# A change to a kernel

A Trainium2 kernel in raw Bass. Each change is traced through the code before it is run; then its result is given, and at the end why.

## The inputs

From the reference program:

~~~python
kernel_name = 'mk_sandwich_d2_jaxref_r8_a6b464'
~~~

The reference program's inputs, by name, type and shape:

~~~text
L0_attn_x: float32 [8, 256, 256]
L0_attn_Wq: float32 [256, 256]
L0_attn_Wk: float32 [256, 256]
L0_attn_Wv: float32 [256, 256]
L0_attn_Wo: float32 [256, 256]
L0_ffn_Wr: float32 [64, 256]
L0_ffn_router_bias: float32 [64]
L0_ffn_affinity: float32 [64, 4]
L0_ffn_te_W1: float32 [128, 256]
L0_ffn_te_b1: float32 [128]
L0_ffn_te_W2: float32 [4, 128]
L0_ffn_te_b2: float32 [4]
L0_ffn_Wg: float32 [64, 256, 64]
L0_ffn_Wu: float32 [64, 256, 64]
L0_ffn_Wd: float32 [64, 64, 256]
L0_ffn_Sg: float32 [2, 256, 256]
L0_ffn_Su: float32 [2, 256, 256]
L0_ffn_Sd: float32 [2, 256, 256]
L1_attn_Wq: float32 [128, 256]
L1_attn_Wk: float32 [128, 256]
L1_attn_Wv: float32 [256, 256]
L1_attn_Wog: float32 [256, 256]
L1_attn_Wig: float32 [8, 256]
L1_attn_big: float32 [8]
L1_attn_Wfg: float32 [8, 256]
L1_attn_bfg: float32 [8]
L1_attn_gamma: float32 [8, 32]
L1_attn_Wout: float32 [256, 256]
L1_ffn_w_gate: float32 [256, 1024]
L1_ffn_w_up: float32 [256, 1024]
L1_ffn_w_down: float32 [1024, 256]
~~~

## The kernel

This version passes the check below. Parts that the changes do not touch are left out, as marked.

~~~python
from contextlib import ExitStack
import numpy as np
import concourse.bass as bass
from concourse import mybir
ALU = mybir.AluOpType
ACT = mybir.ActivationFunctionType
AXX = mybir.AxisListType.X
F32 = mybir.dt.float32
F32R = mybir.dt.float32r
BF16 = mybir.dt.bfloat16
U32 = mybir.dt.uint32
P = 128
NB, T, D = 8, 256, 256
NT = NB * T // P
KC = D // P
NPASS = 2
NU = 2
NUNIT = NPASS * NU
H0, HD0 = 16, 16
H1, QK1, DV1 = 8, 16, 32
E, FE, TOPK, ND = 64, 64, 4, 4
NPAIR = E // 2
NSH = 4
NJ = NPAIR + NSH
RING = 4
BW = 2 * KC * P + D
NI = 8
STEPS = NUNIT * NI
CAP = 15.0
NEG = -3.0e38
LN_EPS, HEAD_EPS = 1e-5, 1e-6
class Chain:
    def __init__(self, eng, sem, base=0):
        self.eng, self.sem, self.base, self.n = eng, sem, base, 0
    def __call__(self, ins):
        self.n += 1
        ins.then_inc(self.sem, 1)
        self.eng.wait_ge(self.sem, self.base + self.n)
def build(nc, io, out):
    ctx = ExitStack()
    with ctx:
        def sb(name, shape, dt=F32):
            return ctx.enter_context(nc.sbuf_tensor(name, shape, dt))
        def sem(name):
            return ctx.enter_context(nc.semaphore(name))
        S = [ctx.enter_context(nc.psum_tensor(f"S{i}", [P, 512], F32)) for i in range(4)]
        T0 = ctx.enter_context(nc.psum_tensor("T0", [P, 512], F32))
        T1 = ctx.enter_context(nc.psum_tensor("T1", [P, 512], F32))
        Z = ctx.enter_context(nc.psum_tensor("Z", [P, 512], F32))
        O = ctx.enter_context(nc.psum_tensor("O", [P, 512], F32))
        TB = [T0, T1]
        x_sb = sb("x_sb", [P, NT, D])
# ... lines 53 to 64 left out
        def views(name, nbytes):
            arena = sb(name, [P, nbytes // 4])
            at = [0]
            def view(shape, dt=F32):
                n = int(np.prod(shape[1:]))
                words = n if dt in (F32, U32) else (n + 1) // 2
                v = arena[0:shape[0], at[0]:at[0] + words]
                at[0] += words
                assert at[0] * 4 <= nbytes, (name, at[0] * 4)
                if dt != F32:
                    v = v.bitcast(dt)
                if len(shape) == 3:
                    v = v.rearrange("p (a b) -> p a b", b=shape[2])
                if len(shape) == 4:
                    v = v.rearrange("p (a b c) -> p a b c", b=shape[2], c=shape[3])
                return v
            def rewind():
                at[0] = 0
            return view, rewind
        view, rewind = views("attn_w", 24 * 1024)
# ... lines 85 to 101 left out
        raw = sb("raw", [P, RING, BW])
        parts = sb("parts", [P, NI * 2 * BW + 4096], F32R)
        wpart = parts[:, 0:4 * BW].rearrange("p (a k w) -> p a k w", a=2, k=2)
        selE = parts[:, 4 * BW:4 * BW + E * FE].rearrange("p (e f) -> p e f", e=E)
        hp = parts[:, NI * 2 * BW:NI * 2 * BW + 2048].rearrange("p (m k t) -> p m k t", m=2, k=2)
        cpart = parts[:, NI * 2 * BW + 2048:]
        lastw = parts[:, 0:NI * 2 * BW].rearrange("p (n k w) -> p n k w", n=NI, k=2)
        hsp = parts[:, NI * 2 * BW:].rearrange("p (k j t) -> p k j t", k=2, j=4)
        te1 = sb("te1", [P, KC, P])
        te_b1 = sb("te_b1", [P, 1])
# ... lines 112 to 114 left out
        rbias = sb("rbias", [P, E])
        lg_all = sb("lg_all", [P, NT, E])
        xmT = sb("xmT", [P, KC, NB])
        view, rewind = views("work", 42 * 1024)
        xn = view([P, 2, D])
        xnT = view([P, KC, T])
        tmp = view([P, 2, D])
        qT = view([P, 4, T])
        kT = view([P, 4, T])
        vpad = view([P, 2, H0, 2 * HD0])
        prob = [view([P, 2, 384]) for _ in range(3)]
        probT = [view([P, 2, 384]) for _ in range(2)]
        negmax = view([P, 2, H0])
        rowsum = view([P, 2, H0])
        zT = view([P, KC, T])
        xn2 = view([P, 2, D])
        xn2T = view([P, KC, T])
        rewind()
        tdx = view([ND, NB, P])
        eye2 = view([P, E])
        lg = view([P, NT, E])
        rsel = view([P, NT, E])
        comb = view([P, NT, E])
        rmask = view([P, NT, E])
        top = view([P, NT, 8])
        topi = view([P, NT, 8], U32)
        topf = view([P, NT, 8])
        rmx = view([P, NT])
        rZ = view([P, NT])
        rS = view([P, NT])
        dom = view([P, NB, E])
        rewind()
        sgl = [view([P, 512]) for _ in range(2)]
        hf = [view([P, 512]) for _ in range(2)]
        tmp2 = view([P, 2, D])
        hb = view([P, 4, 512])
        ab = view([P, 4, 512])
        c1 = view([P, 1, 512], BF16)
        c2 = view([P, 2, 512], BF16)
        c3 = view([P, 3, 512], BF16)
        tally = view([P, 512], BF16)
        rewind()
        view([P, 2, D])
        view([P, KC, T])
        view([P, 2, D])
        q1 = view([P, 2, T])
        k1 = view([P, 2, T])
        v1 = view([P, 2, H1, DV1 + 1])
        eo = view([P, 2, D])
        gi = view([H1, T])
        gf = view([H1, T])
        gls = view([H1, T])
        gF = view([H1, T])
        gm = view([H1, T])
        gA = view([H1, T])
        gG = view([H1, T])
        ones1 = view([H1, T])
        gcol = view([P, 2, H1])
        em = view([P, 2, H1])
        dec = [view([P, 384]) for _ in range(2)]
        wt = [view([P, 384]) for _ in range(2)]
        den = view([P, 2, H1])
        hn = view([P, 2, D])
        hc = view([P, 2, D])
        sq = view([P, 2, D])
        hT = view([P, KC, T])
        mu = view([P, 16])
        hv = view([P, 16])
        xn4 = view([P, 2, D])
        h1T = sb("h1T", [P, NB])
        tl = sb("tl", [NB, ND])
        tm = sb("tm", [NB, 1])
        td = sb("td", [NB, ND])
        names = """x_in w_a w_te w_raw0 w_raw1 w_raw2 w_raw3 w_ffn w_c pool_c const_done vones
            ln_mv ln_rs
            a_xn a_xt a_xtc a_qk a_q a_k a_vps a_v a_sc a_mx a_exp a_pt a_ptc a_pv a_z a_zt a_ztc a_y
            a_norm a_yr a_xn2 a_x2t a_x2c a_xall a_xlo a_xm a_lg a_lgc
# ... lines 192 to 194 left out
            c_sd c_dec c_w c_pv c_hv c_hr c_ho c_hoT c_hoTc c_y c_xn4 c_x4t c_xhi c_xall c_ones
            d_g d_u d_sg d_h d_abs d_cmp d_hs d_hh d_hl d_dn d_x o_out
            turn_v turn_p turn_t ch0 chc0 cha chr chb chc chd chp chpa chpb chpc chpd""".split()
        s = {n: sem(n) for n in names}
        block = ctx.enter_context(nc.Block())
        def hold(eng, name):
            eng.sem_inc(s[name], 1)
        def halves(bank):
            return bank[:].rearrange("p (a b) -> p a b", b=T)
        def bc(ap, shape):
            return ap.to_broadcast(shape)
        @block.sync
        def _(sp):
            sp.dma_start(x_sb[:], io["x"].rearrange("(n p) d -> p n d", p=P)).then_inc(s["x_in"], 16)
            for dst, name in ((wq0, "wq0"), (wk0, "wk0"), (wv0, "wv0"), (wo0, "wo0"), (wr, "wr")):
                sp.dma_start(dst, io[name]).then_inc(s["w_a"], 16)
            for dst, name in ((te1[:], "te1"), (te_b1[:], "te_b1"), (te2[:], "te2"), (aff[:], "aff")):
                sp.dma_start(dst, io[name]).then_inc(s["w_te"], 16)
            sp.dma_start(te_b2[:], io["te_b2"].partition_broadcast(NB)).then_inc(s["w_te"], 16)
            sp.dma_start(rbias[:], io["rbias"].partition_broadcast(P)).then_inc(s["w_te"], 16)
            for dst, name in ((wq1, "wq1"), (wk1, "wk1"), (wv1, "wv1"), (wog1, "wog1"), (wo1, "wo1"),
                              (wig, "wig"), (wfg, "wfg"), (big, "big"), (bfg, "bfg")):
                sp.dma_start(dst, io[name]).then_inc(s["w_c"], 16)
            sp.dma_start(gam, io["gam"].partition_broadcast(P)).then_inc(s["w_c"], 16)
            def blocks(source, n, load):
                for j in range(n):
                    if not (isinstance(load, int) and load + j < RING):
                        sp.wait_ge(s["f_wl"], load + j - RING + 1)
                    sp.dma_start(raw[:, j % RING, :], source[j]).then_inc(s[f"w_raw{j % RING}"], 16)
            blocks(io["moe"], NJ, 0)
            blocks(io["moe"], NJ, NJ)
            for half in range(2):
                sp.wait_ge(s["f_wl"], NPASS * NJ + half * RING)
                sp.dma_start(raw[:], io["ffn"][half * RING:(half + 1) * RING].rearrange("n p w -> p n w")
                             ).then_inc(s["w_ffn"], 16)
            for u in range(NUNIT):
                sp.wait_ge(s["d_x"], u + 1)
                sp.dma_start(out[u * 512:(u + 1) * 512, :].rearrange("(n p) d -> p n d", p=P),
                             x_sb[:, 4 * u:4 * u + 4, :]).then_inc(s["o_out"], 16)
            sp.wait_ge(s["o_out"], 16 * NUNIT)
        @block.gpsimd
        def _(pool):
            ch = Chain(pool, s["pool_c"])
            pool.memset(ident[:], 0.0)
            pool.memset(identb[:], 0.0)
# ... lines 240 to 243 left out
            pool.memset(vpad, 0.0)
            ch(pool.iota(iota[:], [[1, E]], base=0, channel_multiplier=0, allow_small_or_imprecise_dtypes=True))
            for m in (ident, identb):
                pool.affine_select(out=m[:], in_=m[:], compare_op=ALU.not_equal, fill=1.0, base=0,
                                   pattern=[[-1, P]], channel_multiplier=1)
            pool.affine_select(out=mask_ts[:], in_=mask_ts[:], compare_op=ALU.is_ge, fill=NEG, base=0,
                               pattern=[[-1, P]], channel_multiplier=1)
            pool.affine_select(out=mask_st[:], in_=mask_st[:], compare_op=ALU.is_ge, fill=NEG, base=0,
                               pattern=[[1, P]], channel_multiplier=-1)
            pool.affine_select(out=sel1[:], in_=sel1[:], compare_op=ALU.not_equal, fill=1.0, base=0,
                               pattern=[[-1, H1], [0, P]], channel_multiplier=1).then_inc(s["const_done"], 1)
            def ln_event(event, cp):
                pool.wait_ge(s["ln_mv"], event + 1)
                hold(pool, "turn_p")
                cp(pool.tensor_scalar(veps[:], mv[:, :, 1], LN_EPS, None, ALU.add))
                pool.tensor_tensor(rstd[:], veps[:], mhalf[:, 0:2], ALU.pow).then_inc(s["ln_rs"], 1)
            with pool.Fori(0, 3 * NB) as e:
                ln_event(e, Chain(pool, s["chpa"], e))
            cs = Chain(pool, s["chp"])
            pool.wait_ge(s["a_lgc"], NB)
            cs(pool.memset(eye2, 0.0))
            cs(pool.affine_select(out=eye2, in_=eye2, compare_op=ALU.not_equal, fill=1.0,
                                  base=0, pattern=[[-1, E]], channel_multiplier=1))
            pool.affine_select(out=eye2, in_=eye2, compare_op=ALU.not_equal, fill=1.0,
                               base=-E, pattern=[[-1, E]], channel_multiplier=1).then_inc(s["sel_done"], 1)
            with pool.Fori(3 * NB, 3 * NB + NT // 2) as e:
                ln_event(e, Chain(pool, s["chpb"], e - 3 * NB))
            pool.wait_ge(s["f_post"], NPASS + 1)
            pool.memset(v1, 1.0)
            pool.memset(ones1, 1.0).then_inc(s["c_ones"], 1)
            base = 3 * NB + NT // 2
            def head_event(b, cp):
                pool.wait_ge(s["c_hv"], b + 1)
                hold(pool, "turn_p")
                cp(pool.tensor_scalar(hv, hv, 1.0 / DV1, HEAD_EPS, ALU.mult, ALU.add))
                pool.tensor_tensor(hv, hv, mhalf[:], ALU.pow).then_inc(s["c_hr"], 1)
            cp = Chain(pool, s["chpc"])
            ln_event(base, cp)
            ln_event(base + 1, cp)
            head_event(0, cp)
            with pool.Fori(1, NB - 1) as b:
                cp = Chain(pool, s["chpc"], b * 4 - 1)
                for k in range(3):
                    ln_event(base + b * 3 - 1 + k, cp)
                head_event(b, cp)
            cp = Chain(pool, s["chpc"], 4 * NB - 5)
            for k in range(2):
                ln_event(base + 3 * NB - 4 + k, cp)
            head_event(NB - 1, cp)
            for k in range(2):
                ln_event(base + 3 * NB - 2 + k, cp)
            base += 3 * NB
            with pool.Fori(base, base + NT // 2) as e:
                ln_event(e, Chain(pool, s["chpd"], e - base))
        @block.scalar
        def _(act):
            def input_copy(b):
                act.wait_ge(s["a_xt"], b + 1)
                act.activation(xnT, halves(O), ACT.Copy).then_inc(s["a_xtc"], 1)
            def query_copies(b, groups):
                for g in groups:
                    act.wait_ge(s["a_qk"], b * 4 + g + 1)
                    act.activation(qT[:, g, :], S[g][:, 0:T], ACT.Copy, scale=0.25).then_inc(s["a_q"], 1)
            def exponentials(b, u):
                act.wait_ge(s["a_mx"], b * 8 + u + 1)
                if u >= 3:
                    act.wait_ge(s["a_pt"], b * 8 + u - 2)
                for r in range(2):
                    h = 2 * u + r
                    bank = S[2 * (u % 2) + r]
                    act.activation(prob[u % 3][:, r, 0:128], bank[:, 0:128], ACT.Exp, bias=negmax[:, 0, h:h + 1],
                                   accum_out=rowsum[:, 0, h:h + 1])
                    last = act.activation(prob[u % 3][:, r, 128:384], bank[:, 128:384], ACT.Exp,
                                          bias=negmax[:, 1, h:h + 1], accum_out=rowsum[:, 1, h:h + 1])
                last.then_inc(s["a_exp"], 1)
            def next_input_copies(b):
                act.wait_ge(s["a_x2t"], b + 1)
                act.activation(xn2T, halves(O), ACT.Copy).then_inc(s["a_x2c"], 1)
                act.activation(xr[:, 0, :, bass.ds(b * T, T)], halves(O), ACT.Copy).then_inc(s["a_xall"], 1)
            def attention(b, first, last):
                for u in range(8):
                    exponentials(b, u)
                    if u == 2 and not first:
                        next_input_copies(b - 1)
                    if u == 6 and not last:
                        input_copy(b + 1)
                if not last:
                    query_copies(b + 1, range(4))
                act.wait_ge(s["a_pv"], b * 8 + 8)
                act.activation(zT, halves(Z), ACT.Copy).then_inc(s["a_ztc"], 1)
            input_copy(0)
            query_copies(0, range(4))
            attention(0, True, False)
            with act.Fori(1, NB - 1) as b:
                attention(b, False, False)
            attention(NB - 1, False, True)
# ... lines 340 to 347 left out
            def high_weights(load, j):
                act.wait_ge(s[f"w_raw{j % RING}"], 16 * ((load + j) // RING + 1))
                if load + j >= 2:
                    act.wait_ge(s["f_blk"], load + j - 1)
                act.activation(wpart[:, j % 2, 0, :], raw[:, j % RING, :], ACT.Copy).then_inc(s["f_wh"], 1)
            def experts(p):
                for n in range(NU * NJ):
                    j, m = n // NU, n % NU
                    act.wait_ge(s["f_g"], p * NU * NJ + n + 1)
                    if p * NU * NJ + n >= 2:
                        act.wait_ge(s["f_h"], p * NU * NJ + n - 1)
                    act.activation(sgl[m], S[m][:], ACT.Silu).then_inc(s["f_sg"], 1)
                    act.wait_ge(s["f_h"], p * NU * NJ + n + 1)
                    act.activation(hp[:, m, 0, :], hf[m], ACT.Copy).then_inc(s["f_hh"], 1)
                    if m == 0 and p * NJ + j + 1 < NPASS * NJ:
                        high_weights(0, p * NJ + j + 1)
# ... lines 364 to 366 left out
            def input_copy1(b):
                act.wait_ge(s["c_xt"], b + 1)
                act.activation(xnT, halves(T0), ACT.Copy).then_inc(s["c_xtc"], 1)
            def gate_functions(b):
                act.wait_ge(s["c_gt"], b + 1)
                act.activation(gi, T1[0:H1, 0:T], ACT.Tanh, bias=big15, scale=1.0 / CAP)
                act.activation(gf, T1[0:H1, T:2 * T], ACT.Tanh, bias=bfg15, scale=1.0 / CAP).then_inc(s["c_tanh"], 1)
                act.wait_ge(s["c_tanh"], b + 1)
                act.activation(gf, gf, ACT.Exp, scale=-CAP).then_inc(s["c_ef"], 1)
                act.wait_ge(s["c_ef"], b + 1)
                act.activation(gls, gf, ACT.Ln, bias=1.0).then_inc(s["c_ls"], 1)
            def query_copies1(b):
                for g in range(2):
                    act.wait_ge(s["c_qk"], b * 2 + g + 1)
                    act.activation(q1[:, g, :], S[g][:, 0:T], ACT.Copy, scale=0.25).then_inc(s["c_q"], 1)
            def output_gate(b):
                act.wait_ge(s["c_vog"], b + 1)
                act.activation(eo, halves(S[3]), ACT.Exp, scale=-1.0).then_inc(s["c_eo"], 1)
                act.wait_ge(s["c_gcol"], b + 1)
                act.activation(em, T1[:, 16:32].rearrange("p (a b) -> p a b", b=H1), ACT.Exp,
                               scale=-1.0).then_inc(s["c_em"], 1)
            def final_input_copy(b):
                act.wait_ge(s["c_x4t"], b + 1)
                act.activation(xr[:, 0, :, bass.ds(b * T, T)], halves(T0), ACT.Copy).then_inc(s["c_xhi"], 1)
            def last_high_weights(n):
                act.wait_ge(s["w_ffn"], 16 * (n // RING + 1))
                act.activation(lastw[:, n, 0, :], raw[:, n % RING, :], ACT.Copy).then_inc(s["f_wh"], 1)
            def mlstm(b, first, last):
# ... lines 395 to 411 left out
                act.wait_ge(s["c_hoT"], b + 1)
                act.activation(hT, halves(T0), ACT.Copy).then_inc(s["c_hoTc"], 1)
                if not last:
                    output_gate(b + 1)
# ... lines 416 to 425 left out
            def silu(i):
                act.wait_ge(s["d_g"], i + 1)
                if i >= 2:
                    act.wait_ge(s["d_h"], i - 1)
                act.activation(sgl[i % 2], S[i % 2][:], ACT.Silu).then_inc(s["d_sg"], 1)
            def magnitudes(i):
                act.wait_ge(s["d_h"], i + 1)
                if i % 4 == 0 and i:
                    act.wait_ge(s["d_cmp"], i // 4)
                act.activation(ab[:, i % 4, :], hb[:, i % 4, :], ACT.Abs).then_inc(s["d_abs"], 1)
            def high_hidden(i):
                act.wait_ge(s["d_hs"], i + 1)
                if i >= 4:
                    act.wait_ge(s["d_dn"], i - 3)
                act.activation(hsp[:, 0, i % 4, :], hb[:, i % 4, :], ACT.Copy).then_inc(s["d_hh"], 1)
            silu(0)
            for i in range(STEPS + 3):
# ... lines 443 to 451 left out
        def _(pe):
            def transposes(src, bank):
                for t in range(2):
                    for c in range(KC):
                        last = pe.transpose(bank[:, c * T + t * P:c * T + (t + 1) * P], src[:, t, c * P:(c + 1) * P],
                                            ident[:])
                return last
            def project(dst, lhs, rhs, t):
                for c in range(KC):
                    last = pe.matmul(dst, lhs[:, c, t * P:(t + 1) * P], rhs[:, c, :], start=(c == 0), stop=(c == KC - 1))
                return last
# ... lines 463 to 466 left out
            def input_transposes(b):
                pe.wait_ge(s["a_xn"], b + 1)
                transposes(xn, O).then_inc(s["a_xt"], 1)
            def project_qk(b, g):
                if g == 0:
                    pe.wait_ge(s["a_xtc"], b + 1)
                for w, o in ((wq0, 0), (wk0, T)):
                    for c in range(KC):
                        last = pe.matmul(S[g][:, o:o + T], w[:, c, g * P:(g + 1) * P], xnT[:, c, :],
                                         start=(c == 0), stop=(c == KC - 1))
                last.then_inc(s["a_qk"], 1)
            def project_v(b):
                for t in range(2):
                    last = project(O[:, t * D:(t + 1) * D], xnT, wv0, t)
                last.then_inc(s["a_vps"], 1)
# ... lines 482 to 495 left out
            def prob_transposes(b, u, first):
                pe.wait_ge(s["a_norm"], b * 8 + u + 1)
                if u >= 1:
                    pe.wait_ge(s["a_ptc"], b * 8 + u)
                elif not first:
                    pe.wait_ge(s["a_yr"], b)
                for r in range(2):
                    for c in range(3):
                        last = pe.transpose(TB[r][:, c * P:(c + 1) * P], prob[u % 3][:, r, c * P:(c + 1) * P],
                                            ident[:])
                last.then_inc(s["a_pt"], 1)
            def values(b, u):
                pe.wait_ge(s["a_ptc"], b * 8 + u + 1)
                p0, o = 32 * (u % 4), (u // 4) * T
                for r in range(2):
                    h, pt = 2 * u + r, probT[u % 2][:, r, :]
                    pe.matmul(Z[p0:p0 + 32, o:o + T], vpad[:, 0, h, :], pt[:, 0:256], start=(r == 0), stop=True,
                              skip_group_check=True)
                    last = pe.matmul(Z[p0:p0 + 32, o + 128:o + T], vpad[:, 1, h, :], pt[:, 256:384], start=False,
                                     stop=True, skip_group_check=True)
                last.then_inc(s["a_pv"], 1)
            def next_input_transposes(b):
                pe.wait_ge(s["a_xn2"], b + 1)
                transposes(xn2, O).then_inc(s["a_x2t"], 1)
            def router_logits(b):
                pe.wait_ge(s["a_xall"], b + 2)
                for t in range(2):
                    last = project(O[:, t * E:(t + 1) * E], xn2T, wr, t)
                last.then_inc(s["a_lg"], 1)
# ... lines 525 to 588 left out
            ROWS = (T0, T1, Z, O)
            def three(dst, a, b, start, stop):
                pe.matmul(dst, a(0), b(0), start=start, stop=False, skip_group_check=True)
                pe.matmul(dst, a(0), b(1), start=False, stop=False, skip_group_check=True)
                return pe.matmul(dst, a(1), b(0), start=False, stop=stop, skip_group_check=True)
            def gate_up(bank, which, w, tok):
                for c in range(KC):
                    o = (which * KC + c) * P
                    last = three(bank[:], lambda k: w[:, k, o:o + P], lambda k: xr[:, k, c, tok],
                                 c == 0, c == KC - 1)
                return last
            def rows_down(m, h, w, first, final):
                for t in range(4):
                    bank, o = ROWS[2 * m + t // 2], (t % 2) * D
                    last = three(bank[:, o:o + D], lambda k: h(k)[:, t * P:(t + 1) * P], w,
                                 first and t % 2 == 0, final)
                return last
# ... lines 606 to 622 left out
                def down_unit(n):
                    j, m = n // NU, n % NU
                    pe.wait_ge(s["f_hl"], p * NU * NJ + n + 1)
                    if n == 0:
                        pe.wait_ge(s["f_post"], p + 1)
                    last = rows_down(m, lambda k: hp[:, m, k, :], lambda k: wpart[:, j % 2, k, 2 * KC * P:BW],
                                     j == 0, j == NJ - 1)
                    if m == NU - 1:
                        last.then_inc(s["f_blk"], 1)
# ... lines 632 to 638 left out
            def input_transposes1(b):
                pe.wait_ge(s["c_xn"], b + 1)
                transposes(xn, T0).then_inc(s["c_xt"], 1)
            def gates(b):
                pe.wait_ge(s["c_xtc"], b + 1)
                for w, o in ((wig, 0), (wfg, T)):
                    for c in range(KC):
                        last = pe.matmul(T1[0:H1, o:o + T], w[:, c, :], xnT[:, c, :], start=(c == 0),
                                         stop=(c == KC - 1))
                last.then_inc(s["c_gt"], 1)
            def projections(b):
                for g in range(2):
                    for w, o in ((wq1, 0), (wk1, T)):
                        for c in range(KC):
                            last = pe.matmul(S[g][:, o:o + T], w[:, c, g * P:(g + 1) * P], xnT[:, c, :],
                                             start=(c == 0), stop=(c == KC - 1))
                    last.then_inc(s["c_qk"], 1)
                for t in range(2):
                    project(S[2][:, t * D:(t + 1) * D], xnT, wv1, t)
                    last = project(S[3][:, t * D:(t + 1) * D], xnT, wog1, t)
                last.then_inc(s["c_vog"], 1)
            def gate_columns(b):
                pe.wait_ge(s["c_gates"], b + 1)
                hold(pe, "turn_t")
                for i, src in enumerate((gG, gm)):
                    for t in range(2):
                        o = (2 * i + t) * H1
                        last = pe.transpose(T1[:, o:o + H1], src[:, t * P:(t + 1) * P], ident[0:H1, 0:H1])
                last.then_inc(s["c_gT"], 1)
            def scores1(b, h):
# ... lines 669 to 680 left out
            def values1(b, h):
                pe.wait_ge(s["c_w"], b * H1 + h + 1)
                o = h * (DV1 + 1)
                w = wt[h % 2]
                pe.matmul(Z[:, o:o + 33], w[:, 0:128], v1[:, 0, h, :], start=True, stop=True)
                pe.matmul(O[:, o:o + 33], w[:, 128:256], v1[:, 0, h, :], start=True, stop=False)
                return pe.matmul(O[:, o:o + 33], w[:, 256:384], v1[:, 1, h, :], start=False, stop=True)
            def final_input_transposes(b):
                pe.wait_ge(s["c_xn4"], b + 1)
                transposes(xn4, T0).then_inc(s["c_x4t"], 1)
            def mlstm(b, first, last):
                pe.wait_ge(s["c_q"], b * 2 + 2)
# ... lines 693 to 712 left out
                pe.wait_ge(s["c_ho"], b + 1)
                transposes(hn, T0).then_inc(s["c_hoT"], 1)
                pe.wait_ge(s["c_hoTc"], b + 1)
                for t in range(2):
                    last_mm = project(T0[:, t * D:(t + 1) * D], hT, wo1, t)
                last_mm.then_inc(s["c_y"], 1)
            input_transposes1(0)
            gates(0)
            projections(0)
            gate_columns(0)
            mlstm(0, True, False)
            with pe.Fori(1, NB - 1) as b:
                mlstm(b, False, False)
            mlstm(NB - 1, False, True)
            final_input_transposes(NB - 1)
            pe.wait_ge(s["c_xall"], NB + 1)
            pe.wait_ge(s["f_wl"], NPASS * NJ + NI)
            def hidden(i):
                u, n = divmod(i, NI)
                if i >= 2:
                    pe.wait_ge(s["d_sg"], i - 1)
                tok = slice(u * 512, (u + 1) * 512)
                gate_up(S[i % 2], 0, lastw[:, n], tok).then_inc(s["d_g"], 1)
                if i >= 2:
                    pe.wait_ge(s["d_h"], i - 1)
                gate_up(S[2 + i % 2], 1, lastw[:, n], tok).then_inc(s["d_u"], 1)
            def down2(i):
                u, n = divmod(i, NI)
                pe.wait_ge(s["d_hl"], i + 1)
                if n == 0 and u >= 2:
                    pe.wait_ge(s["d_x"], u - 1)
                rows_down(u % 2, lambda k: hsp[:, k, n % 4, :], lambda k: lastw[:, n, k, 2 * KC * P:BW],
                          n == 0, n == NI - 1).then_inc(s["d_dn"], 1)
            for i in range(STEPS + 5):
                if i < STEPS:
                    hidden(i)
                if i >= 5:
                    down2(i - 5)
        @block.vector
        def _(dve):
            def ln_stats(srcs, event, ch):
                hold(dve, "turn_v")
                for t, src in enumerate(srcs):
                    last = dve.bn_stats(st[:, t, :], src)
                ch(last)
                hold(dve, "turn_v")
                for t in range(2):
                    last = dve.bn_aggr(mv[:, t, :], st[:, t, :])
                last.then_inc(s["ln_mv"], 1)
                dve.wait_ge(s["ln_rs"], event + 1)
            def ln_apply(dsts, srcs):
                for t, (dst, src) in enumerate(zip(dsts, srcs)):
                    last = dve.tensor_scalar(dst, src, mv[:, t, 0:1], rstd[:, t:t + 1], ALU.subtract, ALU.mult)
                return last
            def tile(i):
                return x_sb[:, bass.ds(i, 1), :].squeeze(1)
            dve.wait_ge(s["x_in"], 16)
            def input_norm(b, ch):
                rows = [tile(2 * b + t) for t in range(2)]
                ln_stats(rows, event(b), ch)
                ln_apply([xn[:, t, :] for t in range(2)], rows).then_inc(s["a_xn"], 1)
            def key_copies(b):
                for g in range(4):
                    dve.wait_ge(s["a_q"], b * 4 + g + 1)
                    dve.tensor_copy(kT[:, g, :], S[g][:, T:2 * T]).then_inc(s["a_k"], 1)
            def value_copy(b):
                dve.wait_ge(s["a_vps"], b + 1)
                for r in range(2):
                    last = dve.tensor_copy(
                        vpad[:, :, r::2, r * HD0:(r + 1) * HD0].rearrange("p t h e -> p (t h) e"),
                        O[:].rearrange("p (t h r e) -> p (t h) r e", t=2, r=2, e=HD0)[:, :, r, :])
                last.then_inc(s["a_v"], 1)
            def maxima(b, u):
                dve.wait_ge(s["a_sc"], b * 8 + u + 1)
                for r in range(2):
                    h = 2 * u + r
                    bank = S[2 * (u % 2) + r]
                    dve.tensor_reduce(negmax[:, 0, h:h + 1], bank[:, 0:128], AXX, ALU.max, negate=True)
                    last = dve.tensor_reduce(negmax[:, 1, h:h + 1], bank[:, 128:384], AXX, ALU.max, negate=True)
                last.then_inc(s["a_mx"], 1)
            def normalise(b, u, ch):
                dve.wait_ge(s["a_exp"], b * 8 + u + 1)
                sums = rowsum[:, :, 2 * u:2 * u + 2]
                ch(dve.reciprocal(sums, sums))
                for r in range(2):
                    h, pr = 2 * u + r, prob[u % 3][:, r, :]
                    dve.tensor_scalar(pr[:, 0:128], pr[:, 0:128], rowsum[:, 0, h:h + 1], None, ALU.mult)
                    last = dve.tensor_scalar(pr[:, 128:384], pr[:, 128:384], rowsum[:, 1, h:h + 1], None, ALU.mult)
                last.then_inc(s["a_norm"], 1)
            def copies(b, u):
                dve.wait_ge(s["a_pt"], b * 8 + u + 1)
                for r in range(2):
                    last = dve.tensor_copy(probT[u % 2][:, r, :], TB[r][:, 0:384])
                last.then_inc(s["a_ptc"], 1)
            def residual(b, ch):
                rows = [tile(2 * b + t) for t in range(2)]
                dve.wait_ge(s["a_y"], b + 1)
                ys = [T1[:, t * D:(t + 1) * D] for t in range(2)]
                ln_stats(ys, post_event(b), ch)
                ch(ln_apply([tmp[:, t, :] for t in range(2)], ys))
                both = x_sb[:, bass.ds(2 * b, 2), :]
                dve.sem_inc(s["a_yr"], 1)
                ch(dve.tensor_tensor(both, both, tmp, ALU.add))
                ln_stats(rows, post_event(b) + 1, ch)
                ln_apply([xn2[:, t, :] for t in range(2)], rows).then_inc(s["a_xn2"], 1)
            def router_copies(b):
                dve.wait_ge(s["a_x2c"], b + 1)
                dve.tensor_reduce(xmT[:, :, bass.ds(b, 1)], xn2T, AXX, ALU.add).then_inc(s["a_xm"], 1)
                dve.wait_ge(s["a_xall"], b + 2)
                dve.tensor_tensor(xr[:, 1, :, bass.ds(b * T, T)], xn2T, xr[:, 0, :, bass.ds(b * T, T)],
                                  ALU.subtract).then_inc(s["a_xlo"], 1)
                dve.wait_ge(s["a_lg"], b + 1)
                dve.tensor_copy(lg_all[:, bass.ds(2 * b, 2), :],
                                O[:, 0:2 * E].rearrange("p (t e) -> p t e", e=E)).then_inc(s["a_lgc"], 1)
            def event(b):
                return b if isinstance(b, int) and b == 0 else 3 * b - 2
            def post_event(b):
                return 3 * b + (1 if isinstance(b, int) and b == NB - 1 else 2)
            def attention(b, first, last):
                ch = Chain(dve, s["cha"], A_LINKS(b))
                for u in range(11):
                    if u < 8:
# ... lines 835 to 848 left out
                return ch.n
            ch = Chain(dve, s["ch0"])
            input_norm(0, ch)
            key_copies(0)
            dve.wait_ge(s["const_done"], 1)
            value_copy(0)
            def A_LINKS(b):
                return 0 if isinstance(b, int) and b == 0 else 9 + (b - 1) * 13
            assert attention(0, True, False) == 9
            with dve.Fori(1, NB - 1) as b:
                assert attention(b, False, False) == 13
            n = attention(NB - 1, False, True)
            ch = Chain(dve, s["cha"], A_LINKS(NB - 1) + n)
            residual(NB - 1, ch)
            router_copies(NB - 1)
# ... lines 864 to 867 left out
            ch(dve.tensor_reduce(tm[:], tl[:], AXX, ALU.max, negate=True))
            dve.tensor_scalar(tl[:], tl[:], tm[:, 0:1], None, ALU.add).then_inc(s["t_sub"], 1)
            dve.wait_ge(s["t_exp"], 1)
            ch(dve.tensor_reduce(tm[:], td[:], AXX, ALU.add))
# ... lines 872 to 889 left out
            ch(dve.tensor_copy(topf, topi))
            dve.tensor_tensor(lg, lg, bc(rmx.unsqueeze(2), [P, NT, E]), ALU.subtract).then_inc(s["r_sub"], 1)
            iob = bc(iota[:].unsqueeze(1), [P, NT, E])
            for k in range(TOPK):
# ... lines 894 to 902 left out
            ch(dve.reciprocal(rS, rS))
            dve.tensor_tensor(comb, comb, bc(rS.unsqueeze(2), [P, NT, E]), ALU.mult).then_inc(s["r_comb"], 1)
            dve.wait_ge(s["sel_done"], 1)
            dve.tensor_copy(selE[:], bc(eye2.unsqueeze(2), [P, E, FE]))
# ... lines 907 to 911 left out
            last.then_inc(s["r_split"], 1)
            def two_tiles(bank, tile, event, ch):
                ys = [bank[:, t * D:(t + 1) * D] for t in range(2)]
                ln_stats(ys, event, ch)
                ch(ln_apply([tmp2[:, t, :] for t in range(2)], ys))
                rows = x_sb[:, tile:tile + 2, :]
                return dve.tensor_tensor(rows, rows, tmp2, ALU.add)
            def pass_residual(p, event, ch, done):
                for k, bank in enumerate((T0, T1, Z, O)):
                    last = two_tiles(bank, 8 * p + 2 * k, event + k, ch)
                    if k < 3:
                        ch(last)
                last.then_inc(done, 1)
            def low_weights(load, j):
                dve.wait_ge(s["f_wh"], load + j + 1)
                dve.tensor_tensor(wpart[:, j % 2, 1, :], raw[:, j % RING, :], wpart[:, j % 2, 0, :],
                                  ALU.subtract).then_inc(s["f_wl"], 1)
            ch = Chain(dve, s["chb"])
            low_weights(0, 0)
            for p in range(NPASS):
                for n in range(NU * NJ):
# ... lines 933 to 940 left out
                    dve.wait_ge(s["f_hh"], i + 1)
                    dve.tensor_tensor(hp[:, m, 1, :], hf[m], hp[:, m, 0, :], ALU.subtract).then_inc(s["f_hl"], 1)
                    if m == 0 and p * NJ + j + 1 < NPASS * NJ:
                        low_weights(0, p * NJ + j + 1)
# ... lines 945 to 952 left out
            def input_norm1(b, ch):
                rows = [tile(2 * b + t) for t in range(2)]
                ln_stats(rows, base + event(b), ch)
                ln_apply([xn[:, t, :] for t in range(2)], rows).then_inc(s["c_xn"], 1)
            def scans(b, ch):
                dve.wait_ge(s["c_ls"], b + 1)
                dve.tensor_scalar(gi, gi, CAP, None, ALU.mult)
                ch(dve.tensor_scalar(gls, gls, -1.0, None, ALU.mult))
                dve.tensor_tensor_scan(gF, ones1, gls, 0.0, ALU.mult, ALU.add)
                ch(dve.tensor_tensor_scan(gm, gls, gi, 0.0, ALU.add, ALU.max))
            def gate_rows(b):
                dve.tensor_tensor(gA, gF, gm, ALU.subtract)
                dve.tensor_tensor(gG, gi, gF, ALU.subtract).then_inc(s["c_gates"], 1)
            def gate_columns(b):
                dve.wait_ge(s["c_gT"], b + 1)
                dve.tensor_copy(gcol, T1[:, 0:16].rearrange("p (a b) -> p a b", b=H1)).then_inc(s["c_gcol"], 1)
            def key_value_copies(b):
                for g in range(2):
                    dve.wait_ge(s["c_q"], b * 2 + g + 1)
                    dve.tensor_copy(k1[:, g, :], S[g][:, T:2 * T]).then_inc(s["c_k"], 1)
                dve.wait_ge(s["c_vog"], b + 1)
                dve.tensor_copy(v1[:, :, :, 0:DV1].rearrange("p t h e -> p (t h) e"),
                                S[2][:].rearrange("p (h e) -> p h e", e=DV1)).then_inc(s["c_v"], 1)
            def output_gate(b, ch):
                dve.wait_ge(s["c_eo"], b + 1)
                ch(dve.tensor_scalar(eo, eo, 1.0, None, ALU.add))
                ch(dve.reciprocal(eo, eo))
                ch(dve.tensor_tensor(eo, eo, bc(gam.unsqueeze(1), [P, 2, D]), ALU.mult))
            def residual1(b, ch):
                dve.wait_ge(s["c_y"], b + 1)
                ys = [T0[:, t * D:(t + 1) * D] for t in range(2)]
                ln_stats(ys, base + post_event(b), ch)
                ch(ln_apply([tmp[:, t, :] for t in range(2)], ys))
                res = x_sb[:, bass.ds(2 * b, 2), :]
                ch(dve.tensor_tensor(res, res, tmp, ALU.add))
            def final_input_norm(b, ch):
                rows = [tile(2 * b + t) for t in range(2)]
                ln_stats(rows, base + post_event(b) + 1, ch)
                ln_apply([xn4[:, t, :] for t in range(2)], rows).then_inc(s["c_xn4"], 1)
            def final_input_low(b):
                dve.wait_ge(s["c_xhi"], b + 1)
                dve.tensor_tensor(xr[:, 1, :, bass.ds(b * T, T)], halves(T0), xr[:, 0, :, bass.ds(b * T, T)],
                                  ALU.subtract).then_inc(s["c_xall"], 1)
            def weights1(b, h):
                dve.wait_ge(s["c_dec"], b * H1 + h + 1)
                dve.tensor_tensor(wt[h % 2], dec[h % 2], S[h % 2][:, 0:384], ALU.mult).then_inc(s["c_w"], 1)
            def last_low_weights(n):
                dve.wait_ge(s["f_wh"], NPASS * NJ + n + 1)
                dve.tensor_tensor(lastw[:, n, 1, :], raw[:, n % RING, :], lastw[:, n, 0, :],
                                  ALU.subtract).then_inc(s["f_wl"], 1)
            def mlstm(b, ch, first, last):
                for h in range(H1):
                    weights1(b, h)
                    if (first or last) and h % 2 == 1:
                        last_low_weights(h // 2 + (RING if last else 0))
                    if h == 1 and not first:
                        residual1(b - 1, ch)
# ... lines 1010 to 1020 left out
                dve.wait_ge(s["c_pv"], b + 1)
                both = [bank[:, 0:H1 * (DV1 + 1)].rearrange("p (h e) -> p h e", e=DV1 + 1) for bank in (Z, O)]
                for t in range(2):
                    last_op = dve.tensor_copy(den[:, t, :], both[t][:, :, DV1])
                ch(last_op)
                ch(dve.scalar_tensor_tensor(den, den, -1.0, den, ALU.mult, ALU.max))
                ch(dve.tensor_tensor(den, den, em, ALU.max))
                ch(dve.tensor_scalar(den, den, HEAD_EPS, None, ALU.add))
                ch(dve.reciprocal(den, den))
                hn4 = hn.rearrange("p t (h e) -> p t h e", e=DV1)
# ... lines 1031 to 1034 left out
                hnf = hn.rearrange("p t (h e) -> p (t h) e", e=DV1)
                hcf = hc.rearrange("p t (h e) -> p (t h) e", e=DV1)
                sqf = sq.rearrange("p t (h e) -> p (t h) e", e=DV1)
                ch(dve.tensor_reduce(mu, hnf, AXX, ALU.add))
                ch(dve.tensor_scalar(mu, mu, 1.0 / DV1, None, ALU.mult))
                ch(dve.tensor_tensor(hcf, hnf, bc(mu.unsqueeze(2), [P, 16, DV1]), ALU.subtract))
                ch(dve.tensor_tensor(sq, hc, hc, ALU.mult))
                dve.tensor_reduce(hv, sqf, AXX, ALU.add).then_inc(s["c_hv"], 1)
                ch(dve.tensor_tensor(hc, hc, eo, ALU.mult))
                if not last:
                    gate_columns(b + 1)
                dve.wait_ge(s["c_hr"], b + 1)
                dve.tensor_tensor(hnf, hcf, bc(hv.unsqueeze(2), [P, 16, DV1]), ALU.mult).then_inc(s["c_ho"], 1)
                if not last:
                    key_value_copies(b + 1)
            FIRST1, PER1 = 17, 21
            ch = Chain(dve, s["chc"])
            input_norm1(0, ch)
            scans(0, ch)
            gate_rows(0)
            gate_columns(0)
            key_value_copies(0)
            head = ch.n
            mlstm(0, ch, True, False)
            assert ch.n == head + FIRST1, ch.n
            with dve.Fori(1, NB - 1) as b:
                ch = Chain(dve, s["chc"], head + FIRST1 + (b - 1) * PER1)
                mlstm(b, ch, False, False)
                assert ch.n == PER1, ch.n
            ch = Chain(dve, s["chc"], head + FIRST1 + (NB - 2) * PER1)
            mlstm(NB - 1, ch, False, True)
            residual1(NB - 1, ch)
            final_input_norm(NB - 1, ch)
            final_input_low(NB - 1)
            base += 3 * NB
            ch = Chain(dve, s["chd"])
            def low_hidden(i):
                dve.wait_ge(s["d_hh"], i + 1)
                dve.tensor_tensor(hsp[:, 1, i % 4, :], hb[:, i % 4, :], hsp[:, 0, i % 4, :],
                                  ALU.subtract).then_inc(s["d_hl"], 1)
            def product(i):
                dve.wait_ge(s["d_sg"], i + 1)
                dve.wait_ge(s["d_u"], i + 1)
                if i >= 4:
                    dve.wait_ge(s["d_hl"], i - 3)
                dve.tensor_tensor(hb[:, i % 4, :], sgl[i % 2], S[2 + i % 2][:], ALU.mult).then_inc(s["d_h"], 1)
            def compare(dst, j, i):
                dve.wait_ge(s["d_abs"], i - i % 4 + j + 1)
                return dve.tensor_tensor(dst, ab[:, 0:j, :], bc(ab[:, j:j + 1, :], [P, j, 512]), ALU.is_ge)
            c01, c02, c12, c03, c13, c23 = c1[:, 0], c2[:, 0], c2[:, 1], c3[:, 0], c3[:, 1], c3[:, 2]
            rules = (((c01, c02, ALU.add), (c03, ALU.add), ALU.is_ge, 2.0),
                     ((c12, c13, ALU.add), (c01, ALU.subtract), ALU.is_ge, 1.0),
                     ((c23, c02, ALU.subtract), (c12, ALU.subtract), ALU.is_ge, 0.0),
                     ((c03, c13, ALU.add), (c23, ALU.add), ALU.is_le, 1.0))
            def sparsify(i):
                (a, b_, op), (c, op2), keep, least = rules[i % 4]
                ch(dve.tensor_tensor(tally, a, b_, op))
                ch(dve.tensor_tensor(tally, tally, c, op2))
                dve.scalar_tensor_tensor(hb[:, i % 4, :], tally, least, hb[:, i % 4, :],
                                         keep, ALU.mult).then_inc(s["d_hs"], 1)
            def unit_residual(u, k):
                if k == 0:
                    dve.wait_ge(s["d_dn"], NI * (u + 1))
                last = two_tiles(ROWS2[2 * (u % 2) + k], 4 * u + 2 * k, base + 2 * u + k, ch)
                if k:
                    last.then_inc(s["d_x"], 1)
                else:
                    ch(last)
            ROWS2 = (T0, T1, Z, O)
            for i in range(STEPS + 4):
                u, n = divmod(i, NI)
                j = i % 4
                if i >= 4:
                    low_hidden(i - 4)
                    if j < 3:
                        sparsify(i - 3)
                if i < STEPS:
                    if j == 2:
                        ch(compare(c1, 1, i))
                    if j == 3:
                        compare(c2, 2, i)
                    product(i)
                    if j == 3:
                        last = compare(c3, 3, i)
                        last.then_inc(s["d_cmp"], 1)
                        dve.wait_ge(s["d_cmp"], i // 4 + 1)
                        sparsify(i - 3)
                if i < STEPS and u and n in (6, 7):
                    unit_residual(u - 1, n - 6)
            unit_residual(NUNIT - 1, 0)
            unit_residual(NUNIT - 1, 1)
def _laid_out(a):
    def kmajor(w):
        return np.ascontiguousarray(w.reshape(KC, P, -1).transpose(1, 0, 2))
    def heads(w, n, k):
        wt = np.zeros((D, n, 32), w.dtype)
        wt[:, :, :k] = w.T.reshape(D, n, k)
        return kmajor(wt.reshape(D, n * 32))
    def blocks(g, u, d):
        n = g.shape[1] // P
        gu = [w.reshape(KC, P, n, P).transpose(2, 1, 0, 3).reshape(n, P, KC * P) for w in (g, u)]
        return np.concatenate(gu + [d.reshape(n, P, D)], axis=2)
    quads = lambda w: w.reshape(D, 2, P, 4).transpose(0, 1, 3, 2).reshape(D, 1024)
    return {
        "x": a["L0_attn_x"].reshape(NB * T, D),
        "wq0": heads(a["L0_attn_Wq"], H0, HD0), "wk0": heads(a["L0_attn_Wk"], H0, HD0),
        "wv0": kmajor(a["L0_attn_Wv"].T), "wo0": kmajor(a["L0_attn_Wo"].T), "wr": kmajor(a["L0_ffn_Wr"].T),
        "te1": kmajor(a["L0_ffn_te_W1"].T), "te_b1": a["L0_ffn_te_b1"].reshape(P, 1),
        "te2": np.ascontiguousarray(a["L0_ffn_te_W2"].T), "te_b2": a["L0_ffn_te_b2"],
        "aff": np.ascontiguousarray(a["L0_ffn_affinity"].T), "rbias": a["L0_ffn_router_bias"],
        "moe": np.concatenate([
            blocks(a["L0_ffn_Wg"].transpose(1, 0, 2).reshape(D, E * FE), a["L0_ffn_Wu"].transpose(1, 0, 2).reshape(D, E * FE),
                   a["L0_ffn_Wd"].reshape(E * FE, D)),
            blocks(a["L0_ffn_Sg"].transpose(1, 0, 2).reshape(D, 512), a["L0_ffn_Su"].transpose(1, 0, 2).reshape(D, 512),
                   a["L0_ffn_Sd"].reshape(512, D))]),
        "wq1": heads(a["L1_attn_Wq"], H1, QK1), "wk1": heads(a["L1_attn_Wk"], H1, QK1),
        "wv1": kmajor(a["L1_attn_Wv"].T), "wog1": kmajor(a["L1_attn_Wog"].T), "wo1": kmajor(a["L1_attn_Wout"].T),
        "wig": kmajor(a["L1_attn_Wig"].T), "wfg": kmajor(a["L1_attn_Wfg"].T),
        "big": a["L1_attn_big"].reshape(H1, 1), "bfg": a["L1_attn_bfg"].reshape(H1, 1),
        "gam": a["L1_attn_gamma"].reshape(D),
        "ffn": blocks(quads(a["L1_ffn_w_gate"]), quads(a["L1_ffn_w_up"]),
                      a["L1_ffn_w_down"].reshape(2, P, 4, D).transpose(0, 2, 1, 3).reshape(NI * P, D)),
    }
def kernel(**inputs):
    import concourse.bacc as bacc
    from concourse.bass_utils import run_bass_kernel_spmd
    nc = bacc.Bacc("TRN2", target_bir_lowering=False, num_devices=1)
    arrays, io = {}, {}
    for name, v in _laid_out({k: np.asarray(v) for k, v in inputs.items()}).items():
        arrays[f"in_{name}"] = np.ascontiguousarray(v)
        io[name] = nc.dram_tensor(f"in_{name}", v.shape, mybir.dt.from_np(v.dtype), kind="ExternalInput").ap()
    out = nc.dram_tensor("out", (NB * T, D), F32, kind="ExternalOutput").ap()
    build(nc, io, out)
    r = run_bass_kernel_spmd(nc, [arrays], core_ids=[0])
    return r.results[0]["out"].reshape(NB, T, D)
~~~

## The check

Each version is built for the chip and then run in the instruction-level simulator with its race detector on. The run must end, and the outputs must be finite and agree with the reference within bounds. A version can fail by a data race, a semaphore race, a deadlock, NaN or inf, wrong values, a read of memory that it has not written, or a refusal by the build. The simulator fills memory that was never written with NaN and refuses most reads of bytes that still belong to an earlier tile.

## Change 1, to the kernel above

~~~diff
--- before.py
+++ after.py
@@ -152,7 +152,7 @@
         c1 = view([P, 1, 512], BF16)
         c2 = view([P, 2, 512], BF16)
         c3 = view([P, 3, 512], BF16)
-        tally = view([P, 512], BF16)
+        tallies = [view([P, 512], BF16) for _ in range(2)]
         rewind()
         view([P, 2, D])
         view([P, KC, T])
@@ -293,8 +293,18 @@
             for k in range(2):
                 ln_event(base + 3 * NB - 2 + k, cp)
             base += 3 * NB
-            with pool.Fori(base, base + NT // 2) as e:
-                ln_event(e, Chain(pool, s["chpd"], e - base))
+            cp = Chain(pool, s["chpd"])
+            for i in range(STEPS + 4):
+                u, n = divmod(i, NI)
+                if i >= 4:
+                    k = i - 4
+                    pool.wait_ge(s["d_hh"], k + 1)
+                    pool.tensor_tensor(hsp[:, 1, k % 4, :], hb[:, k % 4, :], hsp[:, 0, k % 4, :],
+                                       ALU.subtract).then_inc(s["d_hl"], 1)
+                if i < STEPS and u and n in (5, 6):
+                    ln_event(base + 2 * (u - 1) + n - 5, cp)
+            for k in range(2):
+                ln_event(base + 2 * (NUNIT - 1) + k, cp)
         @block.scalar
         def _(act):
             def input_copy(b):
@@ -751,6 +761,9 @@
         @block.vector
         def _(dve):
             def ln_stats(srcs, event, ch):
+                ln_moments(srcs, ch)
+                dve.wait_ge(s["ln_rs"], event + 1)
+            def ln_moments(srcs, ch):
                 hold(dve, "turn_v")
                 for t, src in enumerate(srcs):
                     last = dve.bn_stats(st[:, t, :], src)
@@ -759,7 +772,6 @@
                 for t in range(2):
                     last = dve.bn_aggr(mv[:, t, :], st[:, t, :])
                 last.then_inc(s["ln_mv"], 1)
-                dve.wait_ge(s["ln_rs"], event + 1)
             def ln_apply(dsts, srcs):
                 for t, (dst, src) in enumerate(zip(dsts, srcs)):
                     last = dve.tensor_scalar(dst, src, mv[:, t, 0:1], rstd[:, t:t + 1], ALU.subtract, ALU.mult)
@@ -1068,10 +1080,6 @@
             final_input_low(NB - 1)
             base += 3 * NB
             ch = Chain(dve, s["chd"])
-            def low_hidden(i):
-                dve.wait_ge(s["d_hh"], i + 1)
-                dve.tensor_tensor(hsp[:, 1, i % 4, :], hb[:, i % 4, :], hsp[:, 0, i % 4, :],
-                                  ALU.subtract).then_inc(s["d_hl"], 1)
             def product(i):
                 dve.wait_ge(s["d_sg"], i + 1)
                 dve.wait_ge(s["d_u"], i + 1)
@@ -1088,26 +1096,31 @@
                      ((c03, c13, ALU.add), (c23, ALU.add), ALU.is_le, 1.0))
             def sparsify(i):
                 (a, b_, op), (c, op2), keep, least = rules[i % 4]
+                tally = tallies[i % 2]
+                if i >= 2:
+                    dve.wait_ge(s["d_hs"], i - 1)
                 ch(dve.tensor_tensor(tally, a, b_, op))
                 ch(dve.tensor_tensor(tally, tally, c, op2))
                 dve.scalar_tensor_tensor(hb[:, i % 4, :], tally, least, hb[:, i % 4, :],
                                          keep, ALU.mult).then_inc(s["d_hs"], 1)
-            def unit_residual(u, k):
+            ROWS = (T0, T1, Z, O)
+            def unit_stats(u, k):
                 if k == 0:
                     dve.wait_ge(s["d_dn"], NI * (u + 1))
-                last = two_tiles(ROWS2[2 * (u % 2) + k], 4 * u + 2 * k, base + 2 * u + k, ch)
+                bank = ROWS[2 * (u % 2) + k]
+                ln_moments([bank[:, t * D:(t + 1) * D] for t in range(2)], ch)
+            def unit_residual(u, k):
+                bank, rows = ROWS[2 * (u % 2) + k], x_sb[:, 4 * u + 2 * k:4 * u + 2 * k + 2, :]
+                dve.wait_ge(s["ln_rs"], base + 2 * u + k + 1)
+                ch(ln_apply([tmp2[:, t, :] for t in range(2)], [bank[:, t * D:(t + 1) * D] for t in range(2)]))
+                ch(dve.tensor_tensor(rows, rows, tmp2, ALU.add))
                 if k:
-                    last.then_inc(s["d_x"], 1)
-                else:
-                    ch(last)
-            ROWS2 = (T0, T1, Z, O)
-            for i in range(STEPS + 4):
+                    dve.sem_inc(s["d_x"], 1)
+            for i in range(STEPS + 3):
                 u, n = divmod(i, NI)
                 j = i % 4
-                if i >= 4:
-                    low_hidden(i - 4)
-                    if j < 3:
-                        sparsify(i - 3)
+                if i >= 4 and j < 3:
+                    sparsify(i - 3)
                 if i < STEPS:
                     if j == 2:
                         ch(compare(c1, 1, i))
@@ -1119,9 +1132,17 @@
                         last.then_inc(s["d_cmp"], 1)
                         dve.wait_ge(s["d_cmp"], i // 4 + 1)
                         sparsify(i - 3)
-                if i < STEPS and u and n in (6, 7):
-                    unit_residual(u - 1, n - 6)
+                if i < STEPS and u:
+                    if n == 5:
+                        unit_stats(u - 1, 0)
+                    if n == 6:
+                        unit_residual(u - 1, 0)
+                        unit_stats(u - 1, 1)
+                if u > 1 and n == 0:
+                    unit_residual(u - 2, 1)
+            unit_stats(NUNIT - 1, 0)
             unit_residual(NUNIT - 1, 0)
+            unit_stats(NUNIT - 1, 1)
             unit_residual(NUNIT - 1, 1)
 def _laid_out(a):
     def kmajor(w):
~~~

### Trace

1. The hunks in order.
 - `tally` becomes `tallies`, two [P,512] BF16 views in the `work` arena.
 - Pool: the `Fori` of eight `ln_event`s becomes a static loop. It holds the low-part subtraction (reads `hb` and `hsp[:,0]`, writes `hsp[:,1]`, waits `d_hh`, increments `d_hl`) and six of the eight events; the last two follow it in a tail, with one chain on `chpd`.
 - DVE: `ln_stats` is split into `ln_moments` plus the `ln_rs` wait.
 - DVE: `low_hidden` is removed.
 - DVE: `sparsify` picks a tally by `i % 2` and waits `d_hs`.
 - DVE: `unit_residual` is split into `unit_stats` and `unit_residual`, `d_x` now comes from a `sem_inc`, and `ROWS2` is renamed `ROWS`.
 - DVE: the main loop has 35 trips, the `low_hidden` calls are gone, and statistics move to n = 5 and 6, with the second residual at n = 0 of a later unit.

2. Space. The overlay from `sgl` holds 4096+4096+2048+8192+8192+1024+2048+3072 = 32768 bytes. The tallies take 32768–33792 and 33792–34816, below 43008. In the mLSTM overlay, `hc` is 30976–33024, `sq` 33024–35072 and `hT` starts at 35072. In that overlay the new tally therefore covers only `sq`, whose printed writer and reader are DVE instructions. The last batch's `c_hr` wait follows the reduction's `c_hv` through Pool, so both accesses have completed.

3. `ln_stats` calls `ln_moments`, then `dve.wait_ge(s["ln_rs"], event + 1)`. The instructions and their order are unchanged for the earlier callers. `ln_moments` is defined before anything calls it.

4. Pool event numbers. The printed Pool `base` is 24+8 = 32, then 32+24 = 56. For u = 1, n = 5 gives base+0 and n = 6 gives base+1; u = 2 gives +2, +3; u = 3 gives +4, +5; the tail gives +6, +7. That is eight events in increasing order, as `NT // 2` = 8. `cp` runs chpd from 1 to 8 over one chain. The DVE `base` start is in lines left out; its formula `base + 2 * u + k` for the event is the one used before.

5. DVE statistics order: (0,0) at i=13; (0,1) at 14; (1,0) at 21; (1,1) at 22; (2,0) at 29; (2,1) at 30; (3,0) and (3,1) in the tail. Residuals: (0,0) at 14 before stats (0,1); (0,1) at 16 (`u > 1 and n == 0`); (1,0) at 22; (1,1) at 24; (2,0) at 30; (2,1) at 32, which is u = 4 and inside `range(35)`; then both of unit 3. Every residual occurs once, always before the next statistics, and the order agrees with Pool's.

6. Can `mv` or `rstd` be overwritten between statistics and residual? From (0,1) at i=14 to its residual at i=16 no other `ln_moments` runs. Pool writes `rstd` only after the next `ln_mv`, and that `bn_aggr` follows `ch(ln_apply(...))`, which waited for the reads. `veps` and `mv` reuse is ordered because each residual waits `ln_rs` before the next statistics. Both buffers keep the right event.

7. Trips of `sparsify`. At i=3 the j == 3 branch runs `sparsify(0)`; i=4,5,6 run 1,2,3; i=7 runs 4; i=31 runs 28; i=32,33,34 run 29,30,31. The dropped trip 35 contained only `low_hidden(31)`, which Pool does at its i=35. Waiting `d_hs >= i-1` covers the reader of the same tally in `sparsify(i-2)`. It counts increments already issued by DVE, so it cannot block on itself.

8. The d_hh waits that left DVE. `product(i)` keeps `dve.wait_ge(s["d_hl"], i - 3)`. Writing `hb[i % 4]` must follow Pool's read for k = i-4, whose increment brings d_hl to i-3: exactly covered. ACT's copy of the same slot increments d_hh, which Pool awaited first, so that read is covered transitively. ACT's magnitude read is covered by `compare`'s `d_abs` wait for the whole group before `d_cmp`.

9. Pool's new reads and write. `hb[:, k % 4]` is finished by `sparsify(k)` with d_hs = k+1; ACT's `high_hidden(k)` waits that value and then increments d_hh, and Pool waits `d_hh >= k+1`. `hsp[:,1,k%4]` was last read by `down2(k-4)`; ACT waits `d_dn >= k-3` before incrementing d_hh, so the overwrite follows. The bytes of `hsp[:,1]` were `cpart` earlier; DVE products follow `d_u` from PE, which is later in PE program order, so Pool is downstream of the old readers. `down2` waits `d_hl >= k+1`, after both halves exist.

10. Legality. All three operands are in SBUF, which meets the Trainium skill's PSUM page rule that GpSimd cannot touch PSUM. A subtracting `tensor_tensor` over [128,512] is an ordinary Pool operation; `ln_event` already uses `tensor_tensor` there. The output is F32R on Pool for the first time among printed lines. The Trainium skill gives no GpSimd rule for writing that dtype, so this remains a residual doubt on refusal or rounding. The warning in the GPSIMD page about consecutive Pool instructions concerns partitions of another core; here each operation stays on the same partitions, and the subtraction uses no earlier Pool output of this loop.

11. Could Pool's in-order queue deadlock against DVE at i=13? Pool runs low(9) and then waits the event of stats (0,0). DVE at 13 runs `sparsify(10)`, then `product(13)` needing d_hl 10: low(9), already ahead of the event. `unit_stats(0,0)` needs d_dn 8, which is `down2(7)` in PE trip 12, needing d_hl 8 from Pool trip 11. PE's `hidden(12)` needs d_sg 11 and d_h 11, both earlier. So `ln_mv` arrives and Pool proceeds.
 At i=14 `product` needs d_hl 11, Pool's low(10), which waits for d_hh 11, after `sparsify(10)` at DVE 13, and comes behind the event of Pool's i=13. Then the residual waits `ln_rs` for an event Pool has already passed or is doing, and stats (0,1) releases Pool's event at its i=14. At 15, low(11) needs `sparsify(11)` of DVE 14. No cycle appears. The ACT loop body is partly left out; its waits are printed in `silu`, `magnitudes` and `high_hidden`.

12. `d_x` and PE. `down2(16)` in PE trip 21 waits d_x 1, given at DVE 16; `down2(24)` in trip 29 waits 2, given at DVE 24. Neither DVE trip depends on those PE trips. Unit 0's late read of T1 at i=16 precedes d_x 1, while PE writes Z and O for unit 1, so no bank meets two engines.
 The `sem_inc` runs after `ch` waited for the addition, so the store by SP sees finished rows. This matters because the PSUM page warns that a sequencer increment alone is no completion signal; the chain wait supplies it.

13. End of the run. At DVE 34 `sparsify(31)` issues; Pool i=35 runs low(31); PE `down2(31)` follows; d_dn 32 lets `unit_stats(3,0)` go. Pool's two tail events pair with stats, residual, stats, residual. d_x reaches 4 and SP finishes.

14. Weighing. No printed line yields a fault. The riskiest access is Pool's read of `hb` and write of `hsp[:,1]`, closed by its `d_hh` wait on one side and, on the other, by the `d_hl` waits of `product` for `hb` and of `down2` for `hsp[:,1]`. The remaining doubt is the F32R output on Pool, which could only show as a refusal or a rounding difference. A pass is expected.

Verdict before the run: it passes the check (chance of passing: 85 in 100).

### Result

The version passed the check.

## Why change 1 passed

A near version failed with a data race:

~~~text
RaceCondition: Single-core race (core 0)
WRITE(work) without proper synchronization with prior op READ(work) which is DVE instruction #2007, but this WRITE is only synchronized with DVE instructions through #2006.
Prior Instruction I-10923 : DVE TensorScalarPtr wait:S[chd]>=3 out=[dt.float32@work_set+2560:[[10752, 128], [1, 512]]] in=[dt.bfloat16@work_set+16384:[[21504, 128], [1, 512]], 2, dt.float32@work_set+2560:[[10752, 128], [1, 512]]] op0=AluOpType.is_ge reverse0=False op1=AluOpType.mult reverse1=False apply_transpose=False is_tensor_scalar_addr=False is_scalar_tensor_tensor=True is_tensor_tensor_scan=False negate_second_output=False  update:S[d_hs]++1
[cut]
~~~

From that version to this one:

~~~diff
--- before.py
+++ after.py
@@ -153,5 +153,5 @@
         c2 = view([P, 2, 512], BF16)
         c3 = view([P, 3, 512], BF16)
-        tally = view([P, 512], BF16)
+        tallies = [view([P, 512], BF16) for _ in range(2)]
         rewind()
         view([P, 2, D])
@@ -1097,4 +1097,7 @@
             def sparsify(i):
                 (a, b_, op), (c, op2), keep, least = rules[i % 4]
+                tally = tallies[i % 2]
+                if i >= 2:
+                    dve.wait_ge(s["d_hs"], i - 1)
                 ch(dve.tensor_tensor(tally, a, b_, op))
                 ch(dve.tensor_tensor(tally, tally, c, op2))
~~~

The weakest place is reuse of the tally. The last instruction of `sparsify`, `dve.scalar_tensor_tensor(hb[:, i % 4, :], tally, ...)`, reads it and increments only `d_hs`; it is not chained. In the kernel before the change, the wait in `low_hidden(i - 4)`, `dve.wait_ge(s["d_hh"], i + 1)`, came before the next `sparsify`. ACT's `d_hh` follows its `d_hs` wait, so that read had finished.

The change moves `low_hidden` to Pool, and that order goes with it. The near version kept one `tally`. Its message names the reading instruction: input at bf16 word 16384 (byte 32768, the tally), output at float word 2560 (byte 10240, `hb` slot 0), `wait:S[chd]>=3`. That fits `sparsify(0)`. The message does not name the writer; it is likely the first `tensor_tensor` of `sparsify(1)`, ordered only through #2006.

Here `tally = tallies[i % 2]` gives `sparsify(1)` other bytes, and `dve.wait_ge(s["d_hs"], i - 1)` makes `sparsify(i)` wait for the read in `sparsify(i - 2)`. The rule comes from the message: a write must be ordered after the earlier read, on DVE's own queue too. What the near version does on a chip is not run.

The trace in hindsight. The forecast was right. Step 7 looked at the tally's reuse: `d_hs >= i-1` "covers the reader of the same tally in `sparsify(i-2)`"; the hazard in the near version's message is of that kind but likely one call apart, from `sparsify(0)` to `sparsify(1)`, and the second tally removes it. Step 8 listed the `d_hh` waits that left DVE, yet it did not say that they had also ordered the tally's reuse; step 14 ranked Pool's `hb` and `hsp[:,1]` accesses above it. The result settles step 10's doubt for the build and simulator: the F32R output on Pool was accepted and the values agreed. Step 4 rested on the left-out start of DVE's `base`, and step 11 on the partly left-out ACT loop.

To carry over. When an instruction moves to another engine and its wait moves with it, list every buffer reuse on the old engine that the wait ordered as a side effect, scratch tiles read by unchained instructions included. For rotating scratch, check that the new wait counts the reader that is a full rotation back.
